# A change to a kernel

A Trainium2 kernel in raw Bass. Each change is traced through the code before it is run; then its result is given, and at the end why.

## The inputs

From the reference program:

~~~python
kernel_name = 'mk_decoder_preln_d2_seqx_r8_a92c1d'
~~~

The reference program's inputs, by name, type and shape:

~~~text
x: float32 [8, 256, 128]
ctx_2048: float32 [8, 256, 256]
mask_BxS2_fk1: float32 [8, 256]
mask_BxS2_ik0: int32 [8, 256]
L0_attn_Wq: float32 [128, 64]
L0_attn_Wk: float32 [128, 64]
L0_attn_Wv: float32 [128, 128]
L0_attn_Wg: float32 [128, 128]
L0_attn_Wgk1: float32 [128, 16]
L0_attn_Wgk2: float32 [16, 64]
L0_attn_bgk2: float32 [64]
L0_attn_norm_w: float32 [16]
L0_attn_Wo: float32 [128, 128]
L0_xattn_W_src: float32 [256, 256]
L0_xattn_b_src: float32 [256]
L0_xattn_W_tgt: float32 [128, 128]
L0_xattn_b_tgt: float32 [128]
L0_xattn_W_out: float32 [128, 256]
L0_xattn_b_out: float32 [128]
L0_ffn_router_w: float32 [128, 8]
L0_ffn_router_b: float32 [8]
L0_ffn_w1: float32 [8, 128, 1024]
L0_ffn_w2: float32 [8, 512, 128]
L1_attn_W_DQ: float32 [128, 32]
L1_attn_W_UQ: float32 [32, 128]
L1_attn_W_QR: float32 [32, 64]
L1_attn_W_DKV: float32 [128, 32]
L1_attn_W_UK: float32 [32, 128]
L1_attn_W_UV: float32 [32, 128]
L1_attn_W_KR: float32 [128, 4]
L1_attn_W_O: float32 [128, 128]
L1_xattn_b: float32 [1]
L1_ffn_w_gate: float32 [128, 8]
L1_ffn_b_gate: float32 [8]
L1_ffn_W1: float32 [8, 128, 512]
L1_ffn_b1: float32 [8, 512]
L1_ffn_W2: float32 [8, 512, 128]
L1_ffn_b2: float32 [8, 128]
~~~

## The kernel

This version passes the check below. Parts that the changes do not touch are left out, as marked.

~~~python
import numpy as np
import concourse.bass as bass
from concourse import mybir
from contextlib import ExitStack
FP32 = mybir.dt.float32
BF16 = mybir.dt.bfloat16
I32 = mybir.dt.int32
U32 = mybir.dt.uint32
ALU = mybir.AluOpType
ACT = mybir.ActivationFunctionType
AX = mybir.AxisListType
B, T, D, DC = 8, 256, 128, 256
P = 128
TILES = B * T // P
QT = 4
QN = QT * P
QUADS = TILES // QT
QB = QN // T
CHUNK = 64
GH, DK, DV = 8, 8, 16
XH, XD = 8, 16
STRIP = 32
XG = XH // 4
Q_PARTS = (0, 0, 0, None, 1, 1, 2)
K_PARTS = (0, 1, 2, None, 0, 1, 0)
SLOT_ROWS = len(Q_PARTS) * XD
ROW_BIAS = 3 * XD
ROW_MAX = ROW_BIAS + 1
MH, MD, MR, ML = 16, 8, 4, 32
MG = MH // 4
EXP, F = 8, 512
SLOTS = 24
EPS = 1e-5
BIG = 1e30
CLIP = 80.0
X_COLS, M_COLS = D + XH, D + MH
CONST_PLAN = [("ident", 128), ("chunk_mask", 128), ("tri", 128), ("ones", 128), ("head_mask", 8),
# ... lines 38 to 41 left out
WEIGHT_PLAN = [("wq", 128), ("wk", 128), ("wv", 128), ("wg", 128), ("wgk1", 16), ("wgk2", 128), ("bgk", 1),
# ... lines 43 to 47 left out
def columns(plan):
    at, out = 0, {}
    for name, n in plan:
        out[name] = (at, n)
        at += n
    return out, at
CC, CN = columns(CONST_PLAN)
WC, WN = columns(WEIGHT_PLAN)
def build(nc, A):
    ctx = ExitStack()
    with ctx:
        def sb(name, shape, dt=FP32):
            return ctx.enter_context(nc.sbuf_tensor(name, shape, dt))
        sems = {}
        def S(name):
            if name not in sems:
                sems[name] = ctx.enter_context(nc.semaphore(name))
            return sems[name]
        cst = sb("cst", [P, CN])
        wts = sb("wts", [P, WN])
        def C(name, rows=P, r0=0):
            a, n = CC[name]
            return cst[r0:r0 + rows, a:a + n]
        def W(name, rows=P, r0=0):
            a, n = WC[name]
            return wts[r0:r0 + rows, a:a + n]
# ... lines 74 to 111 left out
        sel_kp = sb("sel_kp", [P, 3, XH, P], BF16)
        q_parts = sb("q_parts", [P, 3, QN], BF16)
        k_parts = sb("k_parts", [P, 3, QN], BF16)
        qs, ks0 = (t[:, :, :].rearrange("p g t -> p (g t)").bitcast(BF16).rearrange("p (h t) -> p h t", h=XH)
                   for t in (qa, ka))
# ... lines 117 to 125 left out
        on = (xo0, xo1)
        kf, qf = xo0, xo1
        rest = {"k": lat, "q": tq}
        cl = am[:, :, :, :].rearrange("p a h i -> p a (h i)")
# ... lines 130 to 158 left out
        ps = ctx.enter_context(nc.psum_tensor("ps", [P, 8, 512], FP32))
        def bank(b, rows=P, r0=0):
            return ps[r0:r0 + rows, b, :]
        ident = C("ident")
        block = ctx.enter_context(nc.Block())
        def tri3(ap, k):
            return ap.rearrange("p (a b) -> p a b", a=k)
        def dve_wait(v, sem, value):
            v.wait_ge(sem, value)
            v.memset(unused[0:1, 0:1], 0.0)
        def dve_ln(v, n):
            for j in range(QT):
                v.bn_stats(stats[:, j, :], xq[:, j, :]).then_inc(S("ln_stats"), 1)
            dve_wait(v, S("ln_stats"), (n + 1) * QT)
            for j in range(QT):
                i = v.bn_aggr(mv[:, j, :], stats[:, j, :])
            i.then_inc(S("ln_mv"), 1)
            v.wait_ge(S("ln_rstd"), n + 1)
            v.wait_ge(S("ln_mv"), n + 1)
            for j in range(QT):
                v.tensor_scalar(xn[:, j, :], xq[:, j, :], mv[:, j, 0:1], rstd[:, j:j + 1],
                                ALU.subtract, ALU.mult).then_inc(S("ln_xn"), 1)
        def pool_ln(g, n):
            g.wait_ge(S("ln_mv"), n + 1)
            g.tensor_tensor(ve[:, :], mv[:, :, 1], C("eps")[:, 0:QT], ALU.add).then_inc(S("ln_ve"), 1)
            g.wait_ge(S("ln_ve"), n + 1)
            g.tensor_tensor(rstd[:, :], ve[:, :], C("neg_half")[:, 0:QT], ALU.pow).then_inc(S("ln_rstd"), 1)
        def pe_ln(pe, n, b):
            for j in range(QT):
                pe.wait_ge(S("ln_xn"), n * QT + j + 1)
                i = pe.transpose(bank(b)[:, j * P:(j + 1) * P], xn[:, j, :], ident)
            i.then_inc(S("ln_xnT_ps"), 1)
        def act_ln(a, n, b):
            a.wait_ge(S("ln_xnT_ps"), n + 1)
            a.activation(xnT[:, :], bank(b), ACT.Copy).then_inc(S("ln_xnT"), 1)
        def pe_gla(pe, n):
            pe.wait_ge(S("ln_xnT"), 3 * n + 1)
            pe.matmul(bank(3, 16), W("wgk1"), xnT[:, :], start=True, stop=True).then_inc(S("lr_ps"), 1)
            pe.matmul(bank(1), W("wq"), xnT[:, :], start=True, stop=True).then_inc(S("q_ps"), 1)
            pe.wait_ge(S("lr_sb"), n + 1)
            pe.matmul(bank(4), W("wgk2", 16), lr[:, :], start=True, stop=True).then_inc(S("z_ps"), 1)
            pe.matmul(bank(2), W("wk"), xnT[:, :], start=True, stop=True).then_inc(S("k_ps"), 1)
            for w, b, s in (("wv", 5, "v_ps"), ("wg", 6, "g_ps")):
                for j in range(QT):
                    i = pe.matmul(bank(b)[:, j * P:(j + 1) * P], xnT[:, j * P:(j + 1) * P], W(w),
                                  start=True, stop=True)
                i.then_inc(S(s), 1)
            pe.wait_ge(S("kd"), n + 1)
            for j in range(QT):
                i = pe.transpose(bank(3)[:, j * P:(j + 1) * P], kd[:, j * P:(j + 1) * P], ident)
            i.then_inc(S("kdT_ps"), 1)
            def scores(j):
                pe.wait_ge(S("qe_bd"), n * QT + j + 1)
                if j == 3:
                    pe.wait_ge(S("kdn"), n + 1)
                pe.matmul(bank(j), ke_bd[:, j, :], qe_bd[:, j % 2, :, :], start=True, stop=True)\
                  .then_inc(S("sc_ps"), 1)
            def outputs(j):
                b, t = j // 2, j % 2
                pe.wait_ge(S("am"), 2 * (n * QT + j + 1))
                if j == 2:
                    pe.wait_ge(S("silu"), n + 1)
                for h in range(GH):
                    i = pe.matmul(bank(5 + b, STRIP, STRIP * (h % 4))[:, h // 4 * T + t * P:h // 4 * T + (t + 1) * P],
                                  vx[:, j, h, :], am[:, j % 2, h, :], start=True, stop=True, skip_group_check=True)
                i.then_inc(S("o_ps"), 1)
# ... lines 225 to 243 left out
            for c in range(3):
                for b in range(QB):
                    j, r = 2 * b + c // 2, CHUNK * (c % 2)
                    out = bank(4)[:, (c // 2 * QB + b) * D:(c // 2 * QB + b + 1) * D] if c % 2 == 0 \
                        else bank(7)[:, b * D:(b + 1) * D]
                    i = pe.matmul(out, kdn[r:r + CHUNK, j, :], vx[r:r + CHUNK, j, :, 0:DV], start=True, stop=True)
            i.then_inc(S("u_ps"), 1)
# ... lines 251 to 270 left out
        def chunks(ap, odd):
            return ap.rearrange("p (j c t) -> p j c t", c=2, t=CHUNK)[:, :, odd, :]
        def act_gla(a, n):
            a.wait_ge(S("lr_ps"), n + 1)
            a.activation(lr[:, :], bank(3, 16), ACT.Copy).then_inc(S("lr_sb"), 1)
            a.wait_ge(S("z_ps"), n + 1)
            a.activation(absz, bank(4), ACT.Abs, bias=W("bgk")).then_inc(S("absz"), 1)
            a.wait_ge(S("absz"), n + 1)
            a.activation(absz, absz, ACT.Exp, scale=-1.0).then_inc(S("expz"), 1)
            a.wait_ge(S("expz"), n + 1)
            a.activation(absz, absz, ACT.Ln, bias=1.0).then_inc(S("lnz"), 1)
            a.wait_ge(S("v_ps"), n + 1)
            a.activation(vx[:, :, :, 0:DV], bank(5).rearrange("p (a h d) -> p a h d", a=QT, h=GH),
                         ACT.Copy).then_inc(S("v_sb"), 1)
            a.wait_ge(S("cum"), n + 1)
            a.activation(eb, cum, ACT.Exp, scale=1.0 / 16).then_inc(S("eb"), 1)
            a.activation(enb, cum, ACT.Exp, scale=-1.0 / 16).then_inc(S("enb"), 1)
            a.wait_ge(S("ke"), n + 1)
            for odd in range(2):
                r = odd * CHUNK
                i = a.activation(ke_bd[r:r + CHUNK, :, r:r + CHUNK], chunks(ke[r:r + CHUNK, :], odd), ACT.Copy)
            i.then_inc(S("ke_bd"), 1)
            a.wait_ge(S("kdT_ps"), n + 1)
            a.activation(kdn[:, :, :], tri3(bank(3), QT), ACT.Copy).then_inc(S("kdn"), 1)
            a.wait_ge(S("g_ps"), n + 1)
            a.activation(gate[:, :, :], tri3(bank(6), QT), ACT.Silu).then_inc(S("silu"), 1)
            for b in range(QB):
                a.wait_ge(S("o_ps"), n * QT + 2 * b + 2)
                a.activation(go[b], bank(5 + b), ACT.Copy).then_inc(S("go"), 1)
            for b in range(QB):
                t = slice(2 * b, 2 * b + 2)
                a.wait_ge(S("o_tokens"), QB * n + b + 1)
                a.activation(sq[:, t, :], bank(4 + 3 * b)[:, 0:T].rearrange("p (a d) -> p a d", a=2), ACT.Square,
                             scale=float(DV) ** -0.5).then_inc(S("o_sq"), 1)
            for b in range(QB):
                a.wait_ge(S("goT_ps"), QB * n + b + 1)
                a.activation(oT[:, b * T:(b + 1) * T], bank(b)[:, 0:T], ACT.Copy).then_inc(S("goT"), 1)
        sq = kd.rearrange("p (a d) -> p a d", a=QT)
        def dve_gla(v, n):
# ... lines 310 to 318 left out
            for odd in range(2):
                r = odd * CHUNK
                i = v.scalar_tensor_tensor(qe[r:r + CHUNK, :, :], chunks(bank(1, CHUNK, r), odd), float(DK) ** -0.5,
                                           chunks(eb[r:r + CHUNK, :], odd), ALU.mult, ALU.mult)
            i.then_inc(S("qe"), 1)
# ... lines 324 to 327 left out
            eb3 = eb.rearrange("p (c t) -> p c t", t=CHUNK)
            last = eb3[:, :, CHUNK - 1:CHUNK].broadcast_to([P, QN // CHUNK, CHUNK])
            v.tensor_tensor(kd.rearrange("p (c t) -> p c t", t=CHUNK),
                            ke.rearrange("p (c t) -> p c t", t=CHUNK), last, ALU.mult).then_inc(S("kd"), 1)
            def masked(j):
                v.wait_ge(S("sc_ps"), n * QT + j + 1)
                if j >= 2:
                    v.wait_ge(S("o_ps"), n * QT + j - 1)
                for r in (0, CHUNK):
                    v.tensor_tensor(am[r:r + CHUNK, j % 2, :, r:r + CHUNK],
                                    bank(j, CHUNK, r).rearrange("p (h i) -> p h i", h=GH),
                                    C("chunk_mask", CHUNK, r)[:, r:r + CHUNK].unsqueeze(1)
                                    .broadcast_to([CHUNK, GH, CHUNK]), ALU.mult).then_inc(S("am"), 1)
# ... lines 341 to 343 left out
            for c in range(3):
                u = bank(4)[:, c // 2 * QB * D:(c // 2 + 1) * QB * D] if c % 2 == 0 else bank(7)[:, 0:QB * D]
                v.tensor_tensor(st[:, c, :, :], u.rearrange("p (b d) -> p b d", b=QB), bd, ALU.mult)\
                 .then_inc(S("st_u"), 1)
# ... lines 348 to 399 left out
        UB = XH // 2
        UX = QB * UB
        def unit(e):
            return e // UB, 2 * (e % UB)
        ORDER = [("M", 0), ("M", 1), ("M", 2), ("M", 3), ("N", 0), ("M", 4), ("M", 5), ("E", 0), ("M", 6),
                 ("E", 1), ("M", 7), ("E", 2), ("N", 1), ("E", 3), ("E", 4), ("E", 5), ("E", 6), ("E", 7)]
        SCORES = [k for k in ORDER if k[0] != "N"]
        def pair(kind, e):
            return 2 * (SCORES.index((kind, e)) % 3)
        PACK_BANKS = {"k": (2, 4, 6, 7, 2, 4, 6, 7), "q": (6, 7, 4, 5, 6, 7, 6, 7)}
        def pe_project(pe, n):
# ... lines 411 to 421 left out
            i.then_inc(S("xv_ps"), 1)
        def pe_pack(pe, side, n, h):
            banks = PACK_BANKS[side]
            if h == 0:
                pe.wait_ge(S(side + "_part2"), n + 1)
            if banks[h] in banks[:h]:
                last = max(k for k in range(h) if banks[k] == banks[h])
                pe.wait_ge(S(side + "_slots"), XH * n + last + 1)
            if side == "q":
                for part, (lo, rows) in enumerate(((0, 64), (64, 32), (96, 16))):
                    i = pe.matmul(bank(banks[h], rows, lo), sel_qp[:, h, lo:lo + rows], q_parts[:, part, :],
                                  start=True, stop=True)
            else:
                for part in range(3):
                    i = pe.matmul(bank(banks[h]), sel_kp[:, part, h, :], k_parts[:, part, :],
                                  start=(part == 0), stop=(part == 2))
            i.then_inc(S(side + "_slots_ps"), 1)
        def pe_keys(pe, n):
            for h in range(XH):
                pe_pack(pe, "k", n, h)
        def pe_xattn(pe, n, layer):
# ... lines 443 to 446 left out
            def before(k):
                at = SCORES.index(k)
                if at == 0:
                    pe.wait_ge(S("mask_row_in"), 16 * (n + 1))
                if at < UB:
                    pe.wait_ge(S("q_slots"), XH * n + 2 * at + 2)
                if at >= 3:
                    kind, e = SCORES[at - 3]
                    pe.wait_ge(S("mx_read" if kind == "M" else "ex_read"), UX * n + e + 1)
            def max_scores(e):
                b, h0 = unit(e)
                before(("M", e))
                for jj in range(2):
                    for qt in range(2):
                        q0 = b * T + qt * P
                        i = pe.matmul(bank(pair("M", e) + jj)[:, qt * T:(qt + 1) * T],
                                      qs[0:SLOT_ROWS, h0 + jj, q0:q0 + P],
                                      kl[0:SLOT_ROWS, h0 + jj, b * T:(b + 1) * T], start=True, stop=True)
                i.then_inc(S("mx_ps"), 1)
            def exp_scores(e):
                b, h0 = unit(e)
                before(("E", e))
                if e % UB == 0:
                    pe.wait_ge(S("max_in"), 48 * (QB * n + b + 1))
                for jj in range(2):
                    for kt in range(2):
                        k0 = b * T + kt * P
                        i = pe.matmul(bank(pair("E", e) + jj)[:, kt * T:(kt + 1) * T],
                                      kl[0:SLOT_ROWS, h0 + jj, k0:k0 + P],
                                      qs[0:SLOT_ROWS, h0 + jj, b * T:(b + 1) * T], start=True, stop=True)
                i.then_inc(S("ex_ps"), 1)
            def max_rows(b):
                pe.wait_ge(S("nm_parts"), QB * n + b + 1)
                for t in range(2):
                    i = pe.matmul(bank(6 + b, 3 * XH)[:, t * P:(t + 1) * P],
                                  nm_parts[:, 2 * b + t, :, :].rearrange("p l h -> p (l h)"), ident_b[:, :],
                                  start=True, stop=True)
                i.then_inc(S("nm_ps"), 1)
            def values(e):
# ... lines 486 to 489 left out
                if e == 0:
                    pe.wait_ge(S("xva"), n + 1)
                for jj in range(2):
                    g, r = (h0 + jj) // 4, STRIP * ((h0 + jj) % 4)
# ... lines 494 to 499 left out
            def to_tokens(b):
                pe.wait_ge(S("xo"), QB * n + b + 1)
                for t in range(2):
                    for g in range(XG):
                        i = pe.matmul(bank(2 + b)[:, t * X_COLS:(t + 1) * X_COLS],
                                      on[b][:, g * T + t * P:g * T + (t + 1) * P],
                                      C("x_sel")[:, g * X_COLS:(g + 1) * X_COLS], start=(g == 0), stop=(g == XG - 1))
                i.then_inc(S("x_tokens"), 1)
            for h in range(4):
                pe_pack(pe, "q", n, h)
            for kind, e in ORDER:
# ... lines 511 to 515 left out
                elif kind == "N":
                    max_rows(e)
                else:
                    exp_scores(e)
                    if e >= 1:
                        values(e - 1)
            to_tokens(0)
            values(UX - 1)
            to_tokens(1)
            if layer == 0:
                for b in range(QB):
                    pe.wait_ge(S("xon"), QB * n + b + 1)
                    for t in range(2):
                        i = pe.transpose(bank(4 + b)[:, t * P:(t + 1) * P], gate[:, 2 * b + t, :], ident)
                    i.then_inc(S("xoT_ps"), 1)
                for b in range(QB):
                    pe.wait_ge(S("xoT"), QB * n + b + 1)
                    for t in range(2):
                        o, j = bank(b)[:, t * P:(t + 1) * P], 2 * b + t
                        pe.matmul(o, xnT[:, j * P:(j + 1) * P], W("x_out")[:, 0:P], start=True, stop=False)
                        pe.matmul(o, oT[:, j * P:(j + 1) * P], W("x_out")[:, P:2 * P], start=False, stop=False)
                        i = pe.matmul(o, C("ones", 1), W("x_ob", 1), start=False, stop=True)
                    i.then_inc(S("xout_ps"), 1)
        def act_parts(a, side, n, src, scale, ready, count):
            parts = q_parts if side == "q" else k_parts
            a.wait_ge(S(ready), count)
            a.activation(parts[:, 0, :], src, ACT.Copy, scale=scale).then_inc(S(side + "_part0"), 1)
            a.wait_ge(S(side + "_rest"), n + 1)
            a.activation(parts[:, 1, :], rest[side], ACT.Copy).then_inc(S(side + "_part1"), 1)
        def dve_parts(v, side, n, src, scale):
            parts = q_parts if side == "q" else k_parts
            v.wait_ge(S(side + "_part0"), n + 1)
            v.scalar_tensor_tensor(rest[side], src, scale, parts[:, 0, :], ALU.mult, ALU.subtract)\
             .then_inc(S(side + "_rest"), 1)
            v.wait_ge(S(side + "_rest"), n + 1)
            v.wait_ge(S(side + "_part1"), n + 1)
            v.tensor_tensor(parts[:, 2, :], rest[side], parts[:, 1, :], ALU.subtract)\
             .then_inc(S(side + "_part2"), 1)
        def act_slots(a, side, n, layer):
            out, ones = (qs, "q_one") if side == "q" else (ks[layer], "k_ones")
            for h in range(XH):
                a.wait_ge(S(side + "_slots_ps"), XH * n + h + 1)
                a.activation(out[0:SLOT_ROWS, h, :], bank(PACK_BANKS[side][h], SLOT_ROWS), ACT.Identity,
                             bias=C(ones, SLOT_ROWS)).then_inc(S(side + "_slots"), 1)
        def act_key_part(a, part, n, q, layer):
            if part == 1:
                a.wait_ge(S("k_rest"), n + 1)
                a.activation(k_parts[:, 1, :], rest["k"], ACT.Copy).then_inc(S("k_part1"), 1)
                return
            if layer == 0:
                a.wait_ge(S("kf"), n + 1)
            else:
                a.wait_ge(S("k_in"), 16 * (q + 1))
            a.activation(k_parts[:, 0, :], kf if layer == 0 else ctxT[:, 0, :], ACT.Copy)\
             .then_inc(S("k_part0"), 1)
        def dve_keys(v, n, q):
            v.wait_ge(S("xk_ps"), n + 1)
            v.scalar_tensor_tensor(kf, bank(3), W("x_kb"), mask_row[:, bass.ds(q * QN, QN)], ALU.add, ALU.mult)\
             .then_inc(S("kf"), 1)
        def dve_key_parts(v, n, q):
            dve_parts(v, "k", n, kf, 1.0)
            v.wait_ge(S("xv_ps"), n + 1)
            m = mask_col[:, bass.ds(q * QT, QT)].unsqueeze(2).unsqueeze(3).broadcast_to([P, QT, XH, XD])
            v.tensor_tensor(xv[0][:, :, :, 0:XD], bank(5).rearrange("p (a h d) -> p a h d", a=QT, h=XH), m,
                            ALU.mult).then_inc(S("xva"), 1)
        def pool_key_parts(g, n, q):
            g.wait_ge(S("k_part0"), n + 1)
            g.tensor_tensor(rest["k"], ctxT[:, 0, :], k_parts[:, 0, :], ALU.subtract).then_inc(S("k_rest"), 1)
            g.wait_ge(S("k_rest"), n + 1)
            g.wait_ge(S("k_part1"), n + 1)
            g.tensor_tensor(k_parts[:, 2, :], rest["k"], k_parts[:, 1, :], ALU.subtract)\
             .then_inc(S("k_part2"), 1)
        def act_xattn(a, n, q, layer):
            MX = QB * MH // 2
            act_parts(a, "q", n, qf, float(XD) ** -0.5, "qf", n + 1)
            act_slots(a, "q", n, layer)
            if layer == 1:
                a.wait_ge(S("v_in"), 16 * (q + 1))
                a.wait_ge(S("mpv"), MX * (q + 1))
                a.activation(vx[:, :, :, 0:XD], ctxT[:, 1, :].rearrange("p (a h d) -> p a h d", a=QT, h=XH),
                             ACT.Copy).then_inc(S("xva"), 1)
            def copy_values(b):
                a.wait_ge(S("pv"), UX * n + UB * (b + 1))
                a.activation(on[b], bank(6 + b), ACT.Copy).then_inc(S("xo"), 1)
            for kind, e in ORDER:
                if kind == "N":
                    a.wait_ge(S("nm_ps"), QB * n + e + 1)
                    a.activation(nm_rows[:, e * T:(e + 1) * T], bank(6 + e, 3 * XH)[:, 0:T], ACT.Copy)\
                     .then_inc(S("nm_rows"), 1)
                elif kind == "E":
                    if e >= 3:
                        a.wait_ge(S("pv"), UX * n + e - 2)
                    a.wait_ge(S("ex_ps"), UX * n + e + 1)
                    p = pair("E", e)
                    out, scores = pT[:, e % 3, :].rearrange("p (a b) -> p a b", a=2), ps[:, p:p + 2, :]
                    if layer == 0:
                        i = a.activation(out, scores, ACT.Exp)
                    else:
                        i = a.activation(out, scores, ACT.Exp, bias=W("x1_b"))
                    i.then_inc(S("ex_read"), 1)
                    if e == UB + 1:
                        copy_values(0)
            copy_values(1)
            if layer == 0:
                for b in range(QB):
                    a.wait_ge(S("xoT_ps"), QB * n + b + 1)
                    a.activation(oT[:, b * T:(b + 1) * T], bank(4 + b)[:, 0:T], ACT.Copy).then_inc(S("xoT"), 1)
        def dve_xattn(v, n, q, layer):
            cols = bass.ds(q * QN, QN)
            if layer == 0:
                v.wait_ge(S("xq_ps"), n + 1)
                v.scalar_tensor_tensor(qf, bank(1), W("x_qb"), mask_row[:, cols], ALU.add, ALU.mult)\
                 .then_inc(S("qf"), 1)
            else:
                v.wait_ge(S("ln_xnT"), 3 * n + 2)
                hb = has[:, bass.ds(q * QB, QB)].unsqueeze(2).broadcast_to([P, QB, T])
                v.tensor_tensor(tri3(qf, QB), tri3(xnT[:, :], QB), hb, ALU.mult).then_inc(S("qf"), 1)
            v.wait_ge(S("qf"), n + 1)
            dve_parts(v, "q", n, qf, float(XD) ** -0.5)
            STEPS = 4 + layer
            def minus_max(b):
                step = [layer * 4 * QB * QUADS + STEPS * (QB * q + b)]
                def done(i):
                    step[0] += 1
                    i.then_inc(S("nm_step"), 1)
                    v.wait_ge(S("nm_step"), step[0])
                t = slice(2 * b, 2 * b + 2)
                m, r, parts = neg_max[:, t, :], nm_rest[:, t, :], nm_parts[:, t, :, :]
                v.wait_ge(S("mx_read"), UX * n + UB * (b + 1))
                if layer == 1:
                    done(v.tensor_scalar(m, m, W("x1_b"), None, ALU.subtract))
                done(v.tensor_copy(parts[:, :, 0, :], m))
                done(v.tensor_tensor(r, m, parts[:, :, 0, :], ALU.subtract))
                done(v.tensor_copy(parts[:, :, 1, :], r))
                v.tensor_tensor(parts[:, :, 2, :], r, parts[:, :, 1, :], ALU.subtract)\
                 .then_inc(S("nm_parts"), 1)
                done(v.memset(unused[0:1, 0:1], 0.0))
            for b in range(QB):
                for e in range(UB * b, UB * (b + 1)):
                    _, h0 = unit(e)
                    v.wait_ge(S("mx_ps"), UX * n + e + 1)
                    p = pair("M", e)
                    v.tensor_reduce(neg_max[:, 2 * b:2 * b + 2, h0:h0 + 2].rearrange("p t j -> p j t"),
                                    ps[:, p:p + 2, :].rearrange("p j (t k) -> p j t k", t=2), AX.X, ALU.max,
                                    negate=True).then_inc(S("mx_read"), 1)
                minus_max(b)
            for b in range(QB):
                t = slice(2 * b, 2 * b + 2)
                v.wait_ge(S("x_tokens"), QB * n + b + 1)
                o = bank(2 + b)[:, 0:2 * X_COLS].rearrange("p (t c) -> p t c", t=2)
                v.reciprocal(rden[:, t, 0:XH], o[:, :, D:X_COLS]).then_inc(S("xden"), 1)
                v.wait_ge(S("xden"), QB * n + b + 1)
                v.tensor_tensor(gate[:, t, :].rearrange("p t (h d) -> p t h d", h=XH),
                                o[:, :, 0:D].rearrange("p t (h d) -> p t h d", h=XH),
                                rden[:, t, 0:XH].unsqueeze(3).broadcast_to([P, 2, XH, XD]), ALU.mult)\
                 .then_inc(S("xon"), 1)
            for b in range(QB):
                xb = xq[:, 2 * b:2 * b + 2, :]
                if layer == 0:
                    v.wait_ge(S("xout_ps"), QB * n + b + 1)
                    v.tensor_tensor(xb, xb, bank(b)[:, 0:T].rearrange("p (a d) -> p a d", a=2), ALU.add)\
                     .then_inc(S("x2"), 1)
                else:
                    v.wait_ge(S("xon"), QB * n + b + 1)
                    v.tensor_tensor(xb, xb, gate[:, 2 * b:2 * b + 2, :], ALU.add).then_inc(S("x2"), 1)
            v.wait_ge(S("x2"), QB * (n + 1))
        def sp_xattn(sp, n, q, layer):
            sp.wait_ge(S("k_slots"), XH * (n + 1))
            sp.dma_start(ks[layer][ROW_BIAS:ROW_BIAS + 1, :, :],
                         mask_bias[:, bass.ds(q * QN, QN)].unsqueeze(1).broadcast_to([1, XH, QN]))\
              .then_inc(S("mask_row_in"), 16)
            for b in range(QB):
                sp.wait_ge(S("nm_rows"), QB * n + b + 1)
                for part in range(3):
                    sp.dma_start(qs[ROW_MAX + part:ROW_MAX + part + 1, :, b * T:(b + 1) * T],
                                 nm_rows[part * XH:(part + 1) * XH, b * T:(b + 1) * T]).then_inc(S("max_in"), 16)
        MU = MH // 2
        MX = QB * MU
        p_part = [pT[:, c // 2, c % 2 * 512:(c % 2 + 1) * 512] for c in range(4)]
        m_on = [xo0, xo1] + [pT[:, 0, c * 512:(c + 1) * 512] for c in range(2)]
        M_RING = 4
        key_ring = w2[:, 0:M_RING * 2 * T].rearrange("p (u j t) -> p u j t", u=M_RING, j=2)
        def m_head(u, jj):
            hp = u % MU
            return u // MU, hp // 2, STRIP * (2 * (hp % 2) + jj)
        def m_pair(u):
            return 2 * (u % 2)
        def m_bank(b, g):
            return 4 + 2 * b + g // 2
# ... lines 705 to 741 left out
            def values(u):
                b, hp = u // MU, u % MU
                pe.wait_ge(S("mp"), MX * n + u + 1)
                for jj in range(2):
                    r, g = STRIP * (2 * (hp % 2) + jj), hp // 2
                    o = bank(m_bank(b, g), STRIP, r)[:, g % 2 * T:(g % 2 + 1) * T]
                    p = pT[:, u % 3, jj * 512:jj * 512 + 3 * P]
                    pe.matmul(o, vm[:, 2 * b, 2 * hp + jj, :], p[:, 0:T], start=True, stop=False,
                              skip_group_check=True)
                    i = pe.matmul(o[:, P:T], vm[:, 2 * b + 1, 2 * hp + jj, :], p[:, T:T + P], start=False,
                                  stop=True, skip_group_check=True)
                i.then_inc(S("mpv"), 1)
# ... lines 754 to 780 left out
        def act_mla(a, n):
            kb = (3, 4, 6, 7)
            for g in range(MG):
                a.wait_ge(S("mk_ps"), MG * n + g + 1)
                a.activation(ka[:, g, :], bank(kb[g]), ACT.Copy).then_inc(S("mka"), 1)
            a.wait_ge(S("mv_ps"), n + 1)
            a.activation(vm[:, :, :, 0:MD], bank(5).rearrange("p (a h d) -> p a h d", a=QT, h=MH),
                         ACT.Copy).then_inc(S("mva"), 1)
            def copy_values(b):
                a.wait_ge(S("mpv"), MX * n + MU * (b + 1))
                for c in range(2 * b, 2 * b + 2):
                    a.activation(m_on[c], bank(4 + c), ACT.Copy).then_inc(S("mo"), 1)
            def ring(u):
                if u >= M_RING:
                    a.wait_ge(S("ms_ps"), MX * n + u - M_RING + 1)
                for jj in range(2):
                    b, g, r = m_head(u, jj)
                    i = a.activation(key_ring[r:r + STRIP, u % M_RING, jj, :],
                                     ka[r:r + STRIP, g, b * T:(b + 1) * T], ACT.Copy)
                i.then_inc(S("key_ring"), 1)
            a.wait_ge(S("mka"), MG * (n + 1))
            for u in range(3):
                ring(u)
            for u in range(MX):
                if u + 3 < MX:
                    ring(u + 3)
                if u >= 3:
                    a.wait_ge(S("mpv"), MX * n + u - 2)
                a.wait_ge(S("ms_read"), MX * n + u + 1)
                view = [t.rearrange("p (a b) -> p a b", a=2)[:, :, 0:3 * P] for t in (pT[:, u % 3, :], cl[:, u % 2, :])]
                a.activation(view[0], view[1], ACT.Exp, scale=float(MD + MR) ** -0.5).then_inc(S("mp"), 1)
                if u == MU + 2:
                    copy_values(0)
            copy_values(1)
            for b in range(QB):
                a.wait_ge(S("moT_ps"), QB * n + b + 1)
                a.activation(oT[:, b * T:(b + 1) * T], bank(4 + b)[:, 0:T], ACT.Copy).then_inc(S("moT"), 1)
        def dve_mla(v, n):
            v.wait_ge(S("lat_ps"), n + 1)
            def rope(name):
                return C(name).unsqueeze(1).broadcast_to([P, QB, T])
# ... lines 822 to 856 left out
        def pe_router(pe, n, layer):
            pe.wait_ge(S("ln_xnT"), 3 * n + 3)
            for j in range(QT):
                i = pe.matmul(bank(1)[:, j * EXP:(j + 1) * EXP], xnT[:, j * P:(j + 1) * P],
                              W("r%d_w" % layer), start=True, stop=True)
            i.then_inc(S("lg_ps"), 1)
        def dve_router(v, n, q, layer):
            tiles = bass.ds(q * QT, QT)
            v.wait_ge(S("lg_ps"), n + 1)
            v.tensor_tensor(lg[:, tiles, :], bank(1)[:, 0:QT * EXP].rearrange("p (a e) -> p a e", a=QT),
                            W("r%d_b" % layer).unsqueeze(1).broadcast_to([P, QT, EXP]), ALU.add)\
             .then_inc(S("lg"), 1)
            v.tensor_copy(x_all[:, tiles, :], xq[:, :, :]).then_inc(S("x_saved"), 1)
            v.wait_ge(S("xn_saved"), n + 1)
        def act_router(a, n, q):
            a.wait_ge(S("ln_xn"), QT * 3 * (n + 1))
            a.activation(xn_all[:, bass.ds(q * QT, QT), :], xn[:, :, :], ACT.Copy).then_inc(S("xn_saved"), 1)
        def pe_sort(pe, layer):
            pe.wait_ge(S("onehot"), layer + 1)
            oh = onehot[:, :, :].rearrange("p t e -> p (t e)")
            pe.matmul(bank(0)[:, 0:P], C("tri"), oh, start=True, stop=True)
            pe.matmul(bank(1)[:, 0:P], C("ones"), oh, start=True, stop=True).then_inc(S("rank_ps"), 1)
        def act_sort(a, layer):
            a.wait_ge(S("lless"), layer + 1)
            a.activation(lex[:, :, :], lg[:, :, :], ACT.Exp).then_inc(S("lex"), 1)
        SORT_STEPS = 18
        def dve_sort(v, layer):
            step = [layer * SORT_STEPS]
            def done(i):
                step[0] += 1
                i.then_inc(S("sort"), 1)
                v.wait_ge(S("sort"), step[0])
            def over(ap, shape, axis):
                return ap.unsqueeze(axis).broadcast_to(shape)
# ... lines 891 to 915 left out
            done(v.tensor_tensor(incl[:, :, :], incl[:, :, :], cnt[:, :, :], ALU.subtract))
            done(v.scalar_tensor_tensor(incl[:, :, :], over(starts[:, :], et, 2), float(P), incl[:, :, :],
                                        ALU.mult, ALU.add))
            et_t = incl[:, :, :].rearrange("p e t -> p t e")
# ... lines 920 to 929 left out
            if layer == 0:
                for s in range(2):
                    v.memset(ys[:, s, :], 0.0).then_inc(S("y_out%d" % s), 16)
            v.tensor_scalar(slot_e[:, :], slot_f[:, :], float(EXP - 1), None, ALU.min).then_inc(S("slots"), 1)
        TURNS = SLOTS // 2
        def pool_scatter(g, layer):
            g.wait_ge(S("pos"), layer + 1)
            g.wait_ge(S("xn_saved"), QUADS * (layer + 1))
            g.wait_ge(S("zeroed"), 16)
            for t in range(TILES):
                g.indirect_dma_start(A["sorted_x"], bass.IndirectOffsetOnAxis(ap=pos[:, t:t + 1], axis=0),
                                     xn_all[:, t, :], None).then_inc(S("scattered"), 16)
        def pool_gather(g, layer):
            for s in range(2):
                g.wait_ge(S("y_out%d" % s), 16 * ((layer + 1) * TURNS + 1))
            for t in range(TILES):
                g.indirect_dma_start(xn_all[:, t, :], None, A["sorted_y"],
                                     bass.IndirectOffsetOnAxis(ap=pos[:, t:t + 1], axis=0))\
                 .then_inc(S("gathered"), 16)
# ... lines 949 to 966 left out
        def pe_experts(pe, layer):
            pe.wait_ge(S("slots"), layer + 1)
            pe.wait_ge(S("w_in"), 32 * (layer + 1))
            with pe.Fori(0, TURNS) as i:
# ... lines 971 to 977 left out
                for s in range(2):
                    pe.wait_ge(S("xsT"), 2 * n + s + 1)
                    if layer == 0:
                        for half in range(2):
                            k = pe.matmul(bank(4 * s + 1 + half), xsT[:, s, :],
                                          w1[:, bass.ds(es[s] * (2 * F) + half * F, F)], start=True, stop=True)
                    else:
                        k = pe.matmul(bank(4 * s + 1), xsT[:, s, :], w1b[:, bass.ds(es[s] * F, F)],
                                      start=True, stop=True)
# ... lines 987 to 992 left out
                for s in range(2):
                    pe.wait_ge(S("hidT"), 2 * n + s + 1)
                    wsrc = w2 if layer == 0 else w2b
                    for j in range(4):
                        k = pe.matmul(bank(4 * s)[:, 0:D], hidT[:, s, j * P:(j + 1) * P],
                                      wsrc[:, bass.ds(es[s] * (4 * D) + j * D, D)], start=(j == 0), stop=(j == 3))
                    k.then_inc(S("y_ps"), 1)
        def act_experts(a, layer):
            a.wait_ge(S("slots"), layer + 1)
            with a.Fori(0, TURNS) as i:
# ... lines 1003 to 1009 left out
                for s in range(2):
                    a.wait_ge(S("h_ps"), 2 * n + s + 1)
                    if layer == 0:
                        a.activation(act_a[:, s, :], bank(4 * s + 1), ACT.Silu).then_inc(S("silu_a"), 1)
                    else:
                        a.activation(hid[:, s, :], bank(4 * s + 1), ACT.Copy).then_inc(S("hid"), 1)
                for s in range(2):
                    a.wait_ge(S("hT_ps"), 2 * n + s + 1)
                    if layer == 0:
                        a.activation(hidT[:, s, :], bank(4 * s + 3), ACT.Copy).then_inc(S("hidT"), 1)
                    else:
                        for j in range(4):
                            k = a.activation(hidT[:, s, j * P:(j + 1) * P], bank(4 * s + 3)[:, j * P:(j + 1) * P],
                                             ACT.Relu, bias=W("b1")[:, bass.ds(es[s] * 4 + j, 1)])
                        k.then_inc(S("hidT"), 1)
        def dve_experts(v, layer):
            v.wait_ge(S("slots"), layer + 1)
            with v.Fori(0, TURNS) as i:
# ... lines 1028 to 1036 left out
                for s in range(2):
                    v.wait_ge(S("y_ps"), 2 * n + s + 1)
                    v.wait_ge(S("y_out%d" % s), 16 * (n + 1))
                    if layer == 0:
                        v.tensor_copy(ys[:, s, :], bank(4 * s)[:, 0:D]).then_inc(S("ys"), 1)
                    else:
                        v.tensor_tensor(ys[:, s, :], bank(4 * s)[:, 0:D], W("b2")[:, bass.ds(es[s] * D, D)],
                                        ALU.add).then_inc(S("ys"), 1)
        def dve_combine(v, q, layer):
            tiles = bass.ds(q * QT, QT)
            y = xn_all[:, tiles, :]
            p = prob[:, tiles].unsqueeze(2).broadcast_to([P, QT, D])
            v.wait_ge(S("gathered"), 16 * TILES * (layer + 1))
            if layer == 0:
                v.wait_ge(S("x_saved"), QUADS + q)
            v.tensor_tensor(y, y, p, ALU.mult).then_inc(S("yp"), 1)
            v.wait_ge(S("yp"), q + layer * QUADS + 1)
            out = xq[:, :, :] if layer == 0 else x_all[:, tiles, :]
            v.tensor_tensor(out, y, x_all[:, tiles, :], ALU.add).then_inc(S("x_next"), 1)
        def sp_context(sp, q):
            sp.wait_ge(S("k_part2"), QUADS + q)
            sp.wait_ge(S("xva"), QUADS + q)
            sp.dma_start(ctxT[:, 0, :], A["ctxT"][:, 0, bass.ds(q * QN, QN)]).then_inc(S("k_in"), 16)
            sp.dma_start(ctxT[:, 1, :].rearrange("p (a d) -> p a d", a=QT),
                         A["ctxv"][:, bass.ds(q * QT, QT), :]).then_inc(S("v_in"), 16)
# ... lines 1062 to 1098 left out
        def _(g):
# ... lines 1100 to 1117 left out
            pool_gather(g, 0)
            def quad(q, last):
                n = q + QUADS
                for k in range(3):
                    pool_ln(g, 3 * n + k)
                if not last:
                    g.wait_ge(S("x2"), QB * (n + 1))
                    pool_key_parts(g, n + 1, q + 1)
            with g.Fori(0, QUADS - 1) as q:
                quad(q, False)
            quad(QUADS - 1, True)
            pool_scatter(g, 1)
            pool_gather(g, 1)
        @block.scalar
        def _(a):
            a.wait_ge(S("consts_in"), 16)
            a.wait_ge(S("weights_in"), 16)
            a.wait_ge(S("cleared"), 2)
            def quad(q, layer, last):
                n = q + layer * QUADS
                act_slots(a, "k", n, layer)
                act_ln(a, 3 * n, 0)
                act_gla(a, q) if layer == 0 else act_mla(a, q)
                act_ln(a, 3 * n + 1, 0)
                act_xattn(a, n, q, layer)
                if layer == 1 and not last:
                    act_key_part(a, 0, n + 1, q + 1, 1)
                act_ln(a, 3 * n + 2, 0)
                if layer == 0 and not last:
                    act_key_part(a, 0, n + 1, q + 1, 0)
                act_router(a, n, q)
                if not last:
                    act_key_part(a, 1, n + 1, q + 1, layer)
            for part in range(2):
                act_key_part(a, part, 0, 0, 0)
            for layer in range(2):
                with a.Fori(0, QUADS - 1) as q:
                    quad(q, layer, False)
                quad(QUADS - 1, layer, True)
                if layer == 0:
                    for part in range(2):
                        act_key_part(a, part, QUADS, 0, 1)
                act_sort(a, layer)
                act_experts(a, layer)
                if layer == 0:
                    a.wait_ge(S("ring_clear"), 1)
        @block.tensor
        def _(pe):
            pe.wait_ge(S("consts_in"), 16)
            pe.wait_ge(S("weights_in"), 16)
            pe.wait_ge(S("selections"), 8)
            def quad(q, layer, last):
                n = q + layer * QUADS
                pe_keys(pe, n)
                pe_ln(pe, 3 * n, 0)
                pe_gla(pe, q) if layer == 0 else pe_mla(pe, q)
                pe_ln(pe, 3 * n + 1, 0)
                pe_xattn(pe, n, layer)
                if layer == 0 and not last:
                    pe.wait_ge(S("x2"), QB * (n + 1))
                    pe_project(pe, n + 1)
                pe_ln(pe, 3 * n + 2, 0)
                pe_router(pe, n, layer)
# ... lines 1181 to 1184 left out
                quad(QUADS - 1, layer, True)
                pe_sort(pe, layer)
                pe_experts(pe, layer)
                if layer == 0:
                    pe.wait_ge(S("ys"), SLOTS + 2)
        @block.vector
        def _(v):
            v.wait_ge(S("filled"), 1)
            v.wait_ge(S("consts_in"), 16)
            v.wait_ge(S("weights_in"), 16)
            v.wait_ge(S("cleared"), 4)
            v.tensor_copy(ident_b[:, :], ident).then_inc(S("selections"), 1)
            dims = ident.rearrange("p (h d) -> p h d", h=XH)
            for slot, (qp, kp) in enumerate(zip(Q_PARTS, K_PARTS)):
                if qp is not None:
                    at = slice(slot * XD, (slot + 1) * XD)
                    v.tensor_copy(sel_qp[:, :, at], dims)
                    v.tensor_copy(sel_kp[:, kp, :, at], dims).then_inc(S("selections"), 1)
            v.wait_ge(S("mask_in"), 32)
            v.tensor_scalar(mask_bias[:, :], mask_row[0:1, :], 1.0, BIG, ALU.subtract, ALU.mult)\
             .then_inc(S("selections"), 1)
            v.wait_ge(S("selections"), 8)
            dve_keys(v, 0, 0)
            dve_key_parts(v, 0, 0)
            v.wait_ge(S("x_in"), 32)
            def quad(q, last):
                dve_ln(v, 3 * q)
                dve_gla(v, q)
                dve_ln(v, 3 * q + 1)
                dve_xattn(v, q, q, 0)
                dve_ln(v, 3 * q + 2)
                if not last:
                    dve_keys(v, q + 1, q + 1)
                dve_router(v, q, q, 0)
                if not last:
                    v.wait_ge(S("x_saved"), q + 1)
                    v.tensor_copy(xq[:, :, :], x_all[:, bass.ds((q + 1) * QT, QT), :]).then_inc(S("x_out"), 1)
                    dve_key_parts(v, q + 1, q + 1)
                    v.wait_ge(S("x_out"), q + 1)
            with v.Fori(0, QUADS - 1) as q:
                quad(q, False)
            quad(QUADS - 1, True)
            dve_sort(v, 0)
            v.wait_ge(S("mask_in"), 48)
            v.tensor_copy(mask_row[:, :], mask_i[:, :]).then_inc(S("mask1"), 1)
            v.wait_ge(S("mask1"), 1)
            m3 = mask_row[:, :].rearrange("p (b t) -> p b t", b=B)
            v.tensor_reduce(has[:, :], m3, AX.X, ALU.max).then_inc(S("mask1"), 1)
            v.wait_ge(S("mask1"), 2)
            v.tensor_scalar(nothas[:, :], has[:, :], -1.0, 1.0, ALU.mult, ALU.add).then_inc(S("mask1"), 1)
            v.wait_ge(S("mask1"), 3)
            v.tensor_tensor(m3[0:1], m3[0:1], nothas[0:1, :].unsqueeze(2).broadcast_to([1, B, T]), ALU.max)\
             .then_inc(S("mask1"), 1)
            v.wait_ge(S("mask1"), 4)
            v.tensor_scalar(mask_bias[:, :], mask_row[0:1, :], 1.0, BIG, ALU.subtract, ALU.mult)\
             .then_inc(S("mask1"), 1)
            dve_experts(v, 0)
            with v.Fori(0, QUADS) as q:
                n = q + QUADS
                dve_combine(v, q, 0)
                v.wait_ge(S("x_next"), q + 1)
# ... lines 1246 to 1255 left out
def constants():
    c = np.zeros((P, CN), np.float32)
    def put(name, a, r0=0):
        at, n = CC[name]
        a = np.asarray(a, np.float32)
        c[r0:r0 + a.shape[0], at:at + n] = a.reshape(a.shape[0], n)
# ... lines 1262 to 1281 left out
    put("q_rope", np.concatenate([np.tile(cos4, (MH, 1)), np.tile(sin4, (MH, 1))]))
    def to_tokens(heads, size):
        sel = np.zeros((P, heads // 4, D + heads), np.float32)
        for h in range(heads):
            for d in range(size):
                sel[STRIP * (h % 4) + d, h // 4, h * size + d] = 1.0
            sel[STRIP * (h % 4) + XD, h // 4, D + h] = 1.0
        return sel
    put("x_sel", to_tokens(XH, XD))
    put("m_sel", to_tokens(MH, MD))
    sel = np.zeros((P, MG, P), np.float32)
# ... lines 1293 to 1308 left out
def weights(I):
    w = np.zeros((P, WN), np.float32)
    def put(name, a):
        at, n = WC[name]
        w[0:a.shape[0], at:at + n] = a.reshape(a.shape[0], n)
    def strips(m, heads, size, rows=P, r0=0):
        out = np.zeros((rows, heads // 4, 4, STRIP), np.float32)
        out[r0:r0 + m.shape[0], :, :, 0:size] = m.reshape(m.shape[0], heads // 4, 4, size)
        return out.reshape(rows, heads // 4, P)
    swap = np.arange(MR) ^ 1
    put("wq", np.tile(I["L0_attn_Wq"], (1, 2)))
    put("wk", np.tile(I["L0_attn_Wk"], (1, 2)))
# ... lines 1321 to 1323 left out
    put("wgk2", np.tile(I["L0_attn_Wgk2"], (1, 2)))
    put("bgk", np.tile(I["L0_attn_bgk2"], 2)[:, None])
    put("norm_w", np.broadcast_to(I["L0_attn_norm_w"], (P, DV)))
    put("wo", I["L0_attn_Wo"])
    put("x_q", I["L0_xattn_W_tgt"].T)
    src = I["L0_xattn_W_src"]
    kt = src[0:D].T
    put("x_k", np.stack([kt[0:P], kt[P:]], 1))
    put("x_v", np.stack([src[D:].T[0:P], src[D:].T[P:]], 1))
    put("x_qb", I["L0_xattn_b_tgt"][:, None])
    put("x_kb", I["L0_xattn_b_src"][0:D, None])
# ... lines 1335 to 1362 left out
def kernel(**inputs):
# ... lines 1364 to 1367 left out
    I = {k: np.asarray(v) for k, v in inputs.items()}
# ... lines 1369 to 1386 left out
    for name, a in arrays.items():
        a = np.ascontiguousarray(a)
        feed["in_" + name] = a
        A[name] = nc.dram_tensor("in_" + name, a.shape, mybir.dt.from_np(a.dtype), kind="ExternalInput").ap()
    for name in ("sorted_x", "sorted_y"):
        A[name] = nc.dram_tensor(name, (SLOTS * P, D), mybir.dt.float32, kind="Internal").ap()
    A["out"] = nc.dram_tensor("out_x", (P, TILES, D), mybir.dt.float32, kind="ExternalOutput").ap()
# ... lines 1394 to 1398 left out
~~~

## The check

Each version is built for the chip and then run in the instruction-level simulator with its race detector on. The run must end, and the outputs must be finite and agree with the reference within bounds. A version can fail by a data race, a semaphore race, a deadlock, NaN or inf, wrong values, a read of memory that it has not written, or a refusal by the build. The simulator fills memory that was never written with NaN and refuses most reads of bytes that still belong to an earlier tile. The race detector takes semaphore waits and drains, with what follows from them, as order. Queue order serves between TensorE's matmuls and transposes, except in the row-tile case below; on another engine it does not order a compute instruction's write after an earlier compute instruction's read, whatever the distance. It also counts as data races, when nothing orders them, two engines on one PSUM bank and 32-partition quadrant, reads included; two matmuls from different row tiles of one tiling mode into one bank and quadrant; and two Pool instructions in which different Q7 cores both read or both write the same 16 partitions, the cores being counted from each operand's start partition. A wait on an engine's compute instruction covers its earlier compute instructions. Most reads of SBUF or PSUM bytes last written under another tensor's name are refused, padding included.

## Change 1, to the kernel above

~~~diff
--- before.py
+++ after.py
@@ -542,11 +542,13 @@
             a.activation(parts[:, 0, :], src, ACT.Copy, scale=scale).then_inc(S(side + "_part0"), 1)
             a.wait_ge(S(side + "_rest"), n + 1)
             a.activation(parts[:, 1, :], rest[side], ACT.Copy).then_inc(S(side + "_part1"), 1)
-        def dve_parts(v, side, n, src, scale):
+        def dve_rest(v, side, n, src, scale):
             parts = q_parts if side == "q" else k_parts
             v.wait_ge(S(side + "_part0"), n + 1)
             v.scalar_tensor_tensor(rest[side], src, scale, parts[:, 0, :], ALU.mult, ALU.subtract)\
              .then_inc(S(side + "_rest"), 1)
+        def dve_last_part(v, side, n):
+            parts = q_parts if side == "q" else k_parts
             v.wait_ge(S(side + "_rest"), n + 1)
             v.wait_ge(S(side + "_part1"), n + 1)
             v.tensor_tensor(parts[:, 2, :], rest[side], parts[:, 1, :], ALU.subtract)\
@@ -572,8 +574,7 @@
             v.wait_ge(S("xk_ps"), n + 1)
             v.scalar_tensor_tensor(kf, bank(3), W("x_kb"), mask_row[:, bass.ds(q * QN, QN)], ALU.add, ALU.mult)\
              .then_inc(S("kf"), 1)
-        def dve_key_parts(v, n, q):
-            dve_parts(v, "k", n, kf, 1.0)
+        def dve_values(v, n, q):
             v.wait_ge(S("xv_ps"), n + 1)
             m = mask_col[:, bass.ds(q * QT, QT)].unsqueeze(2).unsqueeze(3).broadcast_to([P, QT, XH, XD])
             v.tensor_tensor(xv[0][:, :, :, 0:XD], bank(5).rearrange("p (a h d) -> p a h d", a=QT, h=XH), m,
@@ -631,7 +632,8 @@
                 hb = has[:, bass.ds(q * QB, QB)].unsqueeze(2).broadcast_to([P, QB, T])
                 v.tensor_tensor(tri3(qf, QB), tri3(xnT[:, :], QB), hb, ALU.mult).then_inc(S("qf"), 1)
             v.wait_ge(S("qf"), n + 1)
-            dve_parts(v, "q", n, qf, float(XD) ** -0.5)
+            dve_rest(v, "q", n, qf, float(XD) ** -0.5)
+            dve_last_part(v, "q", n)
             STEPS = 4 + layer
             def minus_max(b):
                 step = [layer * 4 * QB * QUADS + STEPS * (QB * q + b)]
@@ -1140,14 +1142,12 @@
                 act_gla(a, q) if layer == 0 else act_mla(a, q)
                 act_ln(a, 3 * n + 1, 0)
                 act_xattn(a, n, q, layer)
-                if layer == 1 and not last:
-                    act_key_part(a, 0, n + 1, q + 1, 1)
+                if not last:
+                    act_key_part(a, 0, n + 1, q + 1, layer)
                 act_ln(a, 3 * n + 2, 0)
-                if layer == 0 and not last:
-                    act_key_part(a, 0, n + 1, q + 1, 0)
-                act_router(a, n, q)
                 if not last:
                     act_key_part(a, 1, n + 1, q + 1, layer)
+                act_router(a, n, q)
             for part in range(2):
                 act_key_part(a, part, 0, 0, 0)
             for layer in range(2):
@@ -1205,21 +1205,24 @@
              .then_inc(S("selections"), 1)
             v.wait_ge(S("selections"), 8)
             dve_keys(v, 0, 0)
-            dve_key_parts(v, 0, 0)
+            dve_rest(v, "k", 0, kf, 1.0)
+            dve_last_part(v, "k", 0)
             v.wait_ge(S("x_in"), 32)
             def quad(q, last):
                 dve_ln(v, 3 * q)
+                dve_values(v, q, q)
                 dve_gla(v, q)
                 dve_ln(v, 3 * q + 1)
                 dve_xattn(v, q, q, 0)
                 dve_ln(v, 3 * q + 2)
                 if not last:
                     dve_keys(v, q + 1, q + 1)
+                    dve_rest(v, "k", q + 1, kf, 1.0)
                 dve_router(v, q, q, 0)
                 if not last:
                     v.wait_ge(S("x_saved"), q + 1)
                     v.tensor_copy(xq[:, :, :], x_all[:, bass.ds((q + 1) * QT, QT), :]).then_inc(S("x_out"), 1)
-                    dve_key_parts(v, q + 1, q + 1)
+                    dve_last_part(v, "k", q + 1)
                     v.wait_ge(S("x_out"), q + 1)
             with v.Fori(0, QUADS - 1) as q:
                 quad(q, False)
~~~

### Trace

1. The hunks in order.
 - `dve_parts` is split into `dve_rest` (reads `src` and `parts[:, 0]`, writes `rest[side]`, increments `_rest`) and `dve_last_part` (waits `_rest` and `_part1`, writes `parts[:, 2]`, increments `_part2`).
 - `dve_key_parts` loses its parts call and becomes `dve_values`: it waits `xv_ps`, reads `bank(5)`, writes `xv[0]`, increments `xva`.
 - `dve_xattn` calls the two halves back to back for side "q".
 - The scalar `quad` runs key part 0 before `act_ln(a, 3 * n + 2, 0)` in both layers, and key part 1 before `act_router`.
 - The vector prologue does rest and last part for quad 0, with no values. `quad(q)` runs `dve_values(v, q, q)` after `dve_ln(v, 3 * q)`, puts `dve_rest` after `dve_keys`, and keeps `dve_last_part` after the `x_out` copy.

2. The split itself. In `dve_xattn` the sequence is the same as before: wait `q_part0`, write rest, wait `q_rest`, wait `q_part1`, write part 2. The two waits of the second half went with it, so no wait is lost. `dve_last_part` builds its own `parts`. This hunk changes nothing for "q".

3. Can the new scalar order deadlock in layer 0? Take q = 0. ACT finishes `act_xattn`, then waits `kf >= 2`. That increment comes from `dve_keys(v, 1, 1)`, after `dve_ln(v, 2)`. This `dve_ln` waits on `ln_stats`, `ln_mv` and `ln_rstd`, the last from Pool, so it waits on nothing from ACT's later queue. `dve_keys` waits `xk_ps >= 2`, from `pe_project(pe, 1)`, which PE reaches after `x2 >= 2`. PE issues it before `pe_ln(pe, 2, 0)`, so it does not sit behind the wait for `act_ln`. The body of `pe_project` is left out. In the old order `act_ln(2)` needed `ln_xnT_ps`, which lies behind `pe_project` on PE, so the project could already complete without that `act_ln`. ACT therefore passes and increments `k_part0` to 2.

4. Continue that trip. DVE's `dve_rest` waits `k_part0 >= 2`, now met before `act_ln(2)`. It increments `k_rest` to 2. ACT performs `act_ln(2)` after PE's transposes, then part 1 on `k_rest >= 2`, giving `k_part1 = 2`, then `act_router`. DVE in `dve_router` waits `lg_ps >= 1` (PE, after `ln_xnT >= 3`) and `xn_saved >= 1`. Neither is behind something DVE has yet to issue, because `k_rest` was already given. Then `dve_last_part` finds `k_part1 = 2`. The middle trip q = 1 is the same with every value one higher. The last quad, q = 3, has no key work. No cycle appears.

5. Layer 1 moves only part 1 ahead of `act_router`. Its `k_rest` comes from `pool_key_parts`, issued after Pool's three `pool_ln` and `x2 >= QB * (n + 1)`. Pool needs `k_part0`, given by ACT before `act_ln`. Pool's last `pool_ln` needs only DVE's `ln_mv`. The vector side of layer 1 is partly left out, but `ln_mv` precedes its router work inside `dve_ln`, so nothing printed makes Pool depend on `act_router`.

6. Are the bytes of the key parts ordered? `dve_rest` reads `kf`, written by the DVE instruction just before. It waits `k_part0`, which ACT gives only after waiting `kf`, so the read follows completion. `k_parts[:, 0, :]` and `[:, 1, :]` were last read by the packing matmuls of quad n; ACT waited for their `k_slots_ps` in `act_slots` at the start of the same quad. `k_parts[:, 2, :]` is rewritten after `k_part1`, later than that. Where `lat` lives is in left-out lines; between rest and last part only the router and the `xq` copy run on DVE, as printed.

7. The count of `xva`. Before: one in the prologue, three in the loop, total 4 in layer 0. Now: quads 0, 1, 2, 3 give 4. `values` waits `xva >= n + 1` at `e == 0`; quad n's increment precedes `dve_xattn(n)`. `sp_context` with q = 0 waits `QUADS + 0 = 4`, reached in quad 3. Counts hold.

8. Is bank 5 still holding the projected values when the moved read runs, and who writes it next? `dve_values` reads `bank(5)` on all 128 partitions. After `pe_project(n)`, PE runs `pe_ln` in bank 0, the router in bank 1, `pe_keys` in banks 2, 4, 6, 7, then `pe_ln(3n)` in bank 0. None touches bank 5. Then `pe_gla` has `("wv", 5, "v_ps")`: four matmuls into `bank(5)`, all quadrants.

9. What orders those four matmuls after the DVE read? The printed waits in `pe_gla` before them are `ln_xnT >= 3n + 1` and `lr_sb >= n + 1`. For n = 0, `ln_xnT` comes from `act_ln`, which waits `ln_xnT_ps`, from PE transposes that wait `ln_xn` 1, 2, 3, 4. These four increments are attached to the `tensor_scalar` instructions inside `dve_ln(v, 0)`. `dve_values(v, 0, 0)` is issued after them, so a wait on `ln_xn` does not cover it. `lr_sb` comes from ACT's copy of `bank(3, 16)`, gated only by `lr_ps` from PE. No `xva` wait stands in the printed head of `pe_gla`; the first one is in `values` of `pe_xattn`. The first later DVE signal that PE or its helpers need is `kd`, which comes after the wv matmuls.

10. In the old order the read for quad n preceded `dve_ln(3n)` on DVE: in the prologue for n = 0, and before `wait_ge(S("x_out"), q + 1)` otherwise. The chain through `ln_xn` therefore covered it. Moving it below `dve_ln` removed exactly that cover. For n = 2 and n = 3 the same chain, with 12 and 16 in `ln_xn` terms scaled by three norms per quad, still ends before `dve_values`.

11. Consequence: a TensorE write and a VectorE read on bank 5, same quadrants, have no order. The Trainium skill's PSUM page says such access must be guarded by semaphore per bank and quadrant and is not arbitrated. If the matmul lands first, `xv[0]` takes the attention's v instead. The race check depends on order rather than timing, so it is met in the first quad.

12. The destination `xv[0]` is last read by `values` of quad n - 1, and DVE has since waited `x_tokens` behind them, so that write is ordered. The masks used are inputs already loaded in the prologue.

13. Weighing: the semaphore moves on ACT and DVE close without a cycle, and the counts match. The one fault is the unordered bank 5 read in `dve_values` against the wv matmuls of `pe_gla`, present on every schedule from quad 0. Wrong values could follow, but the race is met first. The forecast is a data race.

Verdict before the run: it fails with a data race (chance of passing: 4 in 100).

### Result

The version failed with a data race.

~~~text
PsumBankConflict: PSUM bank conflict (core 0): PE WRITE(ps) and the earlier DVE READ(ps) both use PSUM bank 5, partitions 0-31, and nothing orders them: the earlier instruction is DVE instruction #31 and engine PE is only synchronized with DVE instructions through #30.
Prior Instruction I-3850 : DVE TensorTensor out=[dt.float32@vm_set+256:[[2048, 128], [512, 4], [32, 8], [1, 16]]] in=[dt.float32@ps_set+2560:[[4096, 128], [1, 512]], dt.float32@mask_col_set:R[DVE_tmp_3855][[16, 128], [1, 4], [0, 8], [0, 16]]] op=AluOpType.mult  update:S[xva]++1
Current Instruction I-1677 :  PE Matmult out=[dt.float32@ps_set+2560:[[4096, 128], [1, 128]]] in=[dt.float32@wts_set+256:[[4580, 128], [1, 128]], dt.float32@xnT_set:[[512, 128], [1, 128]]] start_tensor_calc=True stop_tensor_calc=True tile_size=(128, 128) tile_position=(0, 0) 
~~~

## Trying a fix

Steps 8 to 11 found this fault: PE's first `wv` matmul writes bank 5, and DVE #31, the `dve_values` read that increments `xva`, lies just past the #30 reached through `ln_xn`. A repair needs PE to wait for `xva` before `wv`, keeping the moved read.

~~~diff
--- before.py
+++ after.py
@@ -199,4 +199,5 @@
             pe.matmul(bank(4), W("wgk2", 16), lr[:, :], start=True, stop=True).then_inc(S("z_ps"), 1)
             pe.matmul(bank(2), W("wk"), xnT[:, :], start=True, stop=True).then_inc(S("k_ps"), 1)
+            pe.wait_ge(S("xva"), n + 1)
             for w, b, s in (("wv", 5, "v_ps"), ("wg", 6, "g_ps")):
                 for j in range(QT):
~~~

The wait covers the bank 5 read before the four `wv` matmuls. Layer 0 increments `xva` once per quad, so `n + 1` is exact. `dve_values` needs only `xv_ps`, already issued by PE, so no cycle arises, and the next increment follows `x_tokens`. ACT reaches bank 5 only after `v_ps`. The remaining risk is a hidden overlap of `lat` or `xv[0]` with left-out buffers, now that their writes have moved. Chance of passing: 88 in 100.

The patched version passed the check.

The run confirms, in the simulator and not on a chip, that the added wait cures the fault: the bank 5 read is ordered before the `wv` matmuls and no deadlock follows. It stands directly before the `wv` matmuls, no earlier than needed. Putting `dve_values` back before `dve_ln(v, 3 * q)` would also restore the order, at the price of part of the change. The forecast's doubt over `lat` and `xv[0]` concerned left-out lines.

## Why change 1 failed

The deciding rule is that a PSUM bank and quadrant shared by two engines is guarded by a semaphore; it is in the message and in the Trainium skill's PSUM page. In the passing kernel the read stood in `dve_key_parts`, before the `dve_ln` of its quad, so the later `ln_xn` waits covered it.

On a chip. That page measures overlapping accesses as a hardware error with wrong read data, and the matmul may also replace the projection before it is read, so a chip is exposed. No run on a chip is shown.

The trace in hindsight. The forecast was right, and steps 9 and 10 decided it. Step 10 has a false count: "12 and 16 in `ln_xn` terms". The last wait of `pe_ln(pe, 3 * n, 0)` is 3n × 4 + 4, so 28 for n = 2 and 40 for n = 3. Step 4's "every value one higher" is also false: from q = 0 to q = 1 `ln_xnT` rises by three and `x2` by two, though the order is the same. Step 9's "The first later DVE signal that PE or its helpers need is `kd`" rests on left-out lines, since ACT waits `cum` and `ke` earlier and their producers are not printed; both waits follow `v_ps`, so the finding stands. Steps 3 and 5 lean on the left-out `pe_project` and layer 1 vector code. The pass of the patched version settles, in the simulator, the deadlock and count doubts of steps 3 to 7.

To carry over. When a PSUM read is moved below the instructions whose semaphore increments used to cover it, find the next access to that bank and quadrant by another engine, and check that a wait ahead of it, directly or through other engines, reaches an increment on the read or on a later compute instruction or drain of the reading engine.
